# A change to a kernel

A Trainium2 kernel in raw Bass. Each change is traced through the code before it is run; then its result is given, and at the end why.

## The inputs

From the reference program:

~~~python
kernel_name = 'mk_flamingo_gated_d1_seqx_r2_793fd1'
~~~

The reference program's inputs, by name, type and shape:

~~~text
x: float32 [4, 1024, 1024]
ctx_1024: float32 [4, 1024, 512]
g_xattn: float32 [1]
g_ffn: float32 [1]
L0_xattn_in_proj_w: float32 [1024, 512]
L0_xattn_conv_w: float32 [1024, 4]
L0_xattn_conv_b: float32 [1024]
L0_xattn_x_proj_w: float32 [64, 1024]
L0_xattn_dt_proj_w: float32 [1024, 32]
L0_xattn_dt_proj_b: float32 [1024]
L0_xattn_A_log: float32 [1024, 16]
L0_xattn_D: float32 [1024]
L0_ffn_gate_w: float32 [32, 1024]
L0_ffn_gate_bias: float32 [32]
L0_ffn_w1: float32 [32, 1024, 512]
L0_ffn_w2: float32 [32, 512, 1024]
L0_ffn_w3: float32 [32, 1024, 512]
L0_ffn_shared_gate: float32 [1024, 1024]
L0_ffn_shared_up: float32 [1024, 1024]
L0_ffn_shared_down: float32 [1024, 1024]
~~~

## The kernel

This version passes the check below. Parts that the changes do not touch are left out, as marked.

~~~python
from contextlib import ExitStack
import concourse.bass as bass
from concourse import mybir
P = 128
B, L, DM = 4, 1024, 512
DI, NST, DR, DC = 1024, 16, 32, 4
H, F, FS = 1024, 512, 1024
NE, TOPK, NG, TG = 32, 4, 4, 2
CAP = 2 * (2 * 512 * TOPK // NE)
NT = B * L
SCALE, EPS = 2.0, 1e-5
ET = DI // P
KD = DM // P
KH = H // P
TT = NT // P
ST = NE * CAP // P
TPE = CAP // P
HB = 512
NEWTON = 4
ROOT = 3 + 3 * NEWTON
ROUTE = 27
# ... lines 22 to 26 left out
I32 = mybir.dt.int32
U32 = mybir.dt.uint32
AX = mybir.AxisListType.X
def after(eng, sem, value):
    if isinstance(value, int):
        if value > 0:
            eng.wait_ge(sem, value)
    else:
        assert value.min_val > 0
        eng.wait_ge(sem, value)
def turns(eng, n, body, last=False, first=1):
    for i in range(first):
        body(i)
    with eng.Fori(first, n - last) as i:
# ... lines 41 to 46 stand in the diff
    def start(self, turn):
        self.turn, self.n = turn, 0
    def end(self):
        assert self.n == self.per, (self.n, self.per)
    def then(self, ins, gate=None):
        ins.then_inc(self.sem, 1)
        self.n += 1
        self.eng.wait_ge(self.sem, self.turn * self.per + self.n)
        if gate is not None:
            self.eng.sem_inc(gate, 1)
def inverse_root(st, dve, y, var, tmp):
    st.then(dve.tensor_scalar(tmp[:, 0:1], var, EPS, None, ALU.add))
    st.then(dve.tensor_scalar(tmp[:, 1:2].bitcast(I32), tmp[:, 0:1].bitcast(I32), 1, None, ALU.arith_shift_right))
    st.then(dve.tensor_scalar(y.bitcast(I32), tmp[:, 1:2].bitcast(I32), -1.0, float(0x5F3759DF), ALU.mult, ALU.add))
    for _ in range(NEWTON):
        st.then(dve.scalar_tensor_tensor(out=tmp[:, 1:2], in0=y, scalar=y, in1=tmp[:, 0:1], op0=ALU.mult, op1=ALU.mult))
        st.then(dve.tensor_scalar(tmp[:, 1:2], tmp[:, 1:2], -0.5, 1.5, ALU.mult, ALU.add))
        st.then(dve.tensor_tensor(y, y, tmp[:, 1:2], ALU.mult))
# ... lines 65 to 71 stand in the diff
        conv_w = sb("conv_w", [P, ET, DC])
        conv_b = sb("conv_b", [P, ET])
        dt_b = sb("dt_b", [P, ET])
        a_neg = sb("a_neg", [P, ET, NST + 1])
        ctxT = sb("ctxT", [P, KD, L])
        xpad = sb("xpad", [P, 2, L + DC])
# ... lines 78 to 85 left out
        stats = sb("stats", [P, 12])
        mv = sb("mv", [P, 2])
        rstd = sb("rstd", [P, 2, 2])
        root = sb("root", [P, 2])
        psX = [ctx.enter_context(nc.psum_tensor(f"psX{i}", [P, L], F32)) for i in range(2)]
        psD = ctx.enter_context(nc.psum_tensor("psD", [DR + 2 * NST, L], F32))
        s_w = sem("p1_weights")
# ... lines 93 to 98 left out
        s_u = sem("p1_u_ready")
# ... lines 100 to 103 left out
        s_ln = sem("p1_ln_done")
# ... lines 105 to 114 left out
        s_ch = sem("p1_dve_steps")
# ... lines 116 to 119 left out
        block = ctx.enter_context(nc.Block())
# ... lines 121 to 248 left out
        def _(dve):
# ... lines 250 to 253 left out
            def batch(b):
                st.start(b)
                for et in range(ET):
# ... lines 257 to 278 left out
                    dve.scalar_tensor_tensor(out=c, in0=xpad[:, et % 2, DC - 1:DC - 1 + L],
                                             scalar=conv_w[:, et, DC - 1:DC], in1=c, op0=ALU.mult,
                                             op1=ALU.add).then_inc(s_conv, 1)
                for et in range(ET):
# ... lines 283 to 289 left out
                    dve.tensor_tensor(c, ebuf[:, et, :], c, ALU.subtract).then_inc(s_cor, 1)
                    if et >= 2:
                        after(dve, s_dl, b * ET + et - 1)
                        dve.tensor_tensor(ebuf[:, et - 2, :], rbuf[:, et - 2, :], u[:, et - 2, :],
                                          ALU.mult).then_inc(s_du, 1)
                for et in (ET - 2, ET - 1):
                    after(dve, s_dl, b * ET + et + 1)
                    dve.tensor_tensor(ebuf[:, et, :], rbuf[:, et, :], u[:, et, :], ALU.mult).then_inc(s_du, 1)
# ... lines 298 to 300 left out
        def _(pool):
            def batch(b):
                for et in range(ET):
                    after(pool, s_ln, b * ET + et + 1)
                    after(pool, s_cor, b * ET + et + 1)
                    pool.tensor_tensor(lbuf[:, et % 2, :], lbuf[:, et % 2, :], cbuf[:, et % 2, :], ALU.add).then_inc(s_lc, 1)
                    after(pool, s_lc, b * ET + et + 1)
                    pool.tensor_tensor(rbuf[:, et, :], rbuf[:, et, :], lbuf[:, et % 2, :], ALU.add).then_inc(s_dl, 1)
            turns(pool, B, batch)
# ... lines 310 to 316 stand in the diff
        gate = sb("gate2", [P, 1])
        bc = sb("bc", [P, NST, 2, L])
        ad = sb("ad", [P, 2, NST + 1])
        dl = sb("dl", [P, 2, L])
        du = sb("du", [P, 2, L])
# ... lines 322 to 329 left out
        psy = ctx.enter_context(nc.psum_tensor("psy", [P, L], F32))
        pst = ctx.enter_context(nc.psum_tensor("pst", [P, ET, P], F32))
        s_c = sem("p2_constants")
        s_gate = sem("p2_gate")
        s_bc = [sem(f"p2_bc_loaded{n}") for n in range(NST)]
# ... lines 335 to 347 left out
        block = ctx.enter_context(nc.Block())
        @block.sync
        def _(sp):
            def load(i, par):
                sp.dma_start(dl[:, par, :], dr["dl"][i]).then_inc(s_ld[par], 16)
                sp.dma_start(du[:, par, :], dr["du"][i]).then_inc(s_ld[par], 16)
                sp.dma_start(ad[:, par, :], dr["a"][i % ET]).then_inc(s_ld[par], 16)
                sp.dma_start(ut[:, par, :], dr["u"][i]).then_inc(s_ul[par], 16)
                sp.dma_start(sz[:, par, :], dr["sz"][i]).then_inc(s_ul[par], 16)
            def store(i, b, et):
                sp.dma_start(dr["x1"][b].rearrange("(t p) (e c) -> e p t c", p=P, c=P)[et],
                             xl[:, et % 2, :].rearrange("p (t c) -> p t c", c=P)).then_inc(s_xst[et % 2], 16)
# ... lines 360 to 387 left out
        def _(act):
            act.wait_ge(s_c, 32)
            act.activation(gate[:], gate[:], ACT.Tanh).then_inc(s_gate, 1)
            def pair(j):
                for par in range(2):
                    i = j * 2 + par
                    act.wait_ge(s_ld[par], j * 48 + 48)
                    for n in range(NST):
                        after(act, s_scan, i * NST + n - 1)
                        act.activation(da[n % 2][:, :], dl[:, par, :], ACT.Exp, scale=ad[:, par, n:n + 1]).then_inc(s_da, 1)
            turns(act, NU // 2, pair)
        @block.gpsimd
        def _(pool):
            def pair(j):
                for par in range(2):
                    i = j * 2 + par
                    pool.wait_ge(s_ld[par], j * 48 + 48)
                    for n in range(NST):
                        pool.wait_ge(s_bc[n], (j // (ET // 2)) * 16 + 16)
                        after(pool, s_scan, i * NST + n - 1)
                        pool.tensor_tensor(dbu[:, n % 2, :], du[:, par, :], bc[:, n, 0, :], ALU.mult).then_inc(s_dbu, 1)
            turns(pool, NU // 2, pair)
# ... lines 410 to 424 left out
            def residual(i, j, par):
                dve.wait_ge(s_xl[par], j * 16 + 16)
                dve.wait_ge(s_tr, i + 1)
                dve.tensor_tensor(xl[:, par, :], xl[:, par, :], pst[:, :, :].rearrange("p t c -> p (t c)"),
                                  ALU.add).then_inc(s_add, 1)
# ... lines 430 to 453 left out
        def _(pe):
            pe.wait_ge(s_c, 32)
            def spread(i):
                pe.wait_ge(s_t2, i + 1)
                after(pe, s_add, i)
                for t in range(L // P):
                    mm = pe.transpose(pst[:, t, :], yt[:, t * P:(t + 1) * P], ident[:])
                mm.then_inc(s_tr, 1)
            def pair(j):
                for par in range(2):
                    i = j * 2 + par
                    first = isinstance(j, int) and i == 0
                    for n in range(NST):
                        if n == 0:
                            after(pe, s_t1, i)
                        pe.wait_ge(s_hc, i * NST + n + 1)
                        for hb in range(2):
                            mm = pe.matmul(psy[:, hb * HB:(hb + 1) * HB], ident[:], hc[:, n % 2, hb * HB:(hb + 1) * HB],
                                           start=(n == 0), stop=(n == NST - 1))
                        mm.then_inc(s_ys, 1)
                        if n == 1 and not first:
# ... lines 475 to 730 stand in the diff
                scf = sc[:].rearrange("p g e -> p (g e)")
                st.then(dve.tensor_scalar(scores[:], th[:], 0.5, 0.5, ALU.mult, ALU.add))
                st.then(dve.tensor_tensor(scf, scores[:], bias[:], ALU.add), s_fence)
                for g in range(NG):
                    ins = dve.max(gm[:, g, :], sc[:, g, :])
# ... lines 736 to 752 left out
                dve.tensor_reduce(mask[:], oh[:].rearrange("p k e -> p e k"), AX, ALU.add).then_inc(s_mask, 1)
# ... lines 754 to 759 left out
            def queue(t, j, par):
                dve.wait_ge(s_pos, t + 1)
                dve.tensor_tensor(ow[:], oh[:], psR[:, NE:2 * NE].unsqueeze(1).to_broadcast([P, TOPK, NE]),
                                  ALU.mult).then_inc(s_posr, 1)
                dve.wait_ge(s_mask, t + 1)
                dve.wait_ge(s_posr, t + 1)
# ... lines 766 to 772 left out
                dve.tensor_copy(si[:, par, :], sf[:]).then_inc(s_slot, 1)
                dve.scalar_tensor_tensor(out=weights[:, bass.ds(t * TOPK, TOPK)], in0=pos[:], scalar=float(CAP), in1=w4[:],
                                         op0=ALU.is_lt, op1=ALU.mult)
                st.then(dve.tensor_copy(slots[:, bass.ds(t * TOPK, TOPK)], sf[:]))
                st.end()
            def pair(j):
# ... lines 779 to 806 stand in the diff
        raw = sb("raw", [P, 2, WN])
        wsp = sb("wsp", [P, WR, 2, WN], F32R)
        ident = sb("ident4", [P, P])
        ids = sb("ids", [P, IR], I32)
        xg = sb("xg", [P, TPE, H])
        xT = sb("xgT", [P, TPE, 2, KH, P], F32R)
        sg = sb("sg4", [P, TPE, F])
        hT = sb("hT4", [P, TPE, 2, KF, P], F32R)
        ob = sb("ob", [P, TPE, H])
        psG = [ps(f"psG4{t}", [P, F]) for t in range(TPE)]
        psU = [ps(f"psU4{t}", [P, F]) for t in range(TPE)]
        psO = [ps(f"psO4{t}", [P, HB]) for t in range(2)]
        psT = [ps(f"psT4{t}", [P, 4, P]) for t in range(2)]
        s_c = sem("p4_constants")
        s_raw = [sem(f"p4_matrix_loaded{i}") for i in range(2)]
# ... lines 822 to 824 left out
        s_whi = sem("p4_matrix_heads")
        s_wlo = sem("p4_matrix_rests")
# ... lines 827 to 829 left out
        s_g = sem("p4_gate_product")
        s_u = sem("p4_up_product")
        s_sg = sem("p4_silu")
        s_h = sem("p4_hidden")
        s_d = sem("p4_down_product")
        s_oa = sem("p4_out_first_half")
        s_ob = sem("p4_out_second_half")
        s_carry = sem("p4_pool_carry")
        block = ctx.enter_context(nc.Block())
# ... lines 839 to 921 left out
            def product(dst, lhs, rhs, done):
                for n, (l, r) in enumerate(zip(lhs, rhs)):
                    pe.matmul(dst, l[0], r[0], start=(n == 0), stop=False)
                    pe.matmul(dst, l[0], r[1], start=False, stop=False)
                    mm = pe.matmul(dst, l[1], r[0], start=False, stop=(n == len(lhs) - 1))
                mm.then_inc(done, 1)
# ... lines 928 to 1003 left out
        def _(dve):
# ... lines 1005 to 1007 left out
            def matrix_rest(e, j, x, m):
                c, slot = (3 * x + m) % 2, (3 * x + m) % WR
                dve.wait_ge(s_whi, 3 * e + m + 1)
                dve.tensor_tensor(wsp[:, slot, 1, :], raw[:, c, :], f32(wsp[:, slot, 0, :]), ALU.subtract).then_inc(s_wlo, 1)
            def out_half(e, t):
                dve.wait_ge(s_d, 4 * e + 2 * t + 2)
                after(dve, s_obst[t], e * 16)
                dve.tensor_copy(ob[:, t, HB:H], psO[1][:]).then_inc(s_ob, 1)
            def expert(e, j, x):
                last = isinstance(e, int) and e == NE - 1
# ... lines 1018 to 1021 left out
                for t in range(TPE):
                    dve.wait_ge(s_sg, TPE * e + t + 1)
                    dve.wait_ge(s_u, TPE * e + t + 1)
                    dve.tensor_tensor(sg[:, t, :], sg[:, t, :], psU[t][:], ALU.mult).then_inc(s_h, 1)
# ... lines 1026 to 1029 left out
                out_half(e, 1)
            for n in range(HEAD):
                rest("x", n // 2, n, n % 2, xT[:, n // 2, :, 4 * (n % 2):4 * (n % 2) + 4, :], None)
            matrix_rest(0, 0, 0, 0)
            matrix_rest(0, 0, 0, 1)
            turns(dve, NE // XT, four(expert), last=True)
# ... lines 1036 to 1042 stand in the diff
        si = sb("si5", [P, CR, TOPK], I32)
        s_zero = sem("p5_rows_zero")
        s_si = sem("p5_slots")
        s_y = [sem(f"p5_rows_gathered{i}") for i in range(CR)]
        s_ac = [sem(f"p5_acc_loaded{i}") for i in range(CR)]
        s_out = [sem(f"p5_out_stored{i}") for i in range(CR)]
        s_sum = sem("p5_sum_steps")
        s_carry = sem("p5_pool_carry")
        block = ctx.enter_context(nc.Block())
# ... lines 1052 to 1055 left out
                    body(j * CR + r, j, r)
            return turn
        @block.sync
        def _(sp):
            def tile(t, j, r):
                if not (isinstance(t, int) and t < 2):
# ... lines 1062 to 1068 stand in the diff
                sp.dma_start(o[t], ac[:, t % CR, :]).then_inc(s_out[t % CR], 16)
            for s in s_out:
                sp.wait_ge(s, 16 * TT // CR)
        @block.gpsimd
        def _(pool):
            pool.wait_ge(s_zero, CR)
            def tile(t, j, r):
                after(pool, s_sum, (j - 1) * CR * TOPK + (r + 1) * TOPK if not (isinstance(j, int) and j == 0) else 0)
                pool.tensor_copy(si[:, r, :], slots[:, bass.ds(t * TOPK, TOPK)]).then_inc(s_si, 1)
                pool.wait_ge(s_si, t + 1)
                pool.sem_inc(s_carry, 1)
                for k in range(TOPK):
                    pool.indirect_dma_start(y[:, r, k, :], None, dr["ob"],
                                            bass.IndirectOffsetOnAxis(ap=si[:, r, k:k + 1], axis=0),
                                            bounds_check=NE * CAP - 1, oob_is_err=False).then_inc(s_y[r], 16)
            turns(pool, TT // CR, group(tile))
        @block.vector
        def _(dve):
            for r in range(CR):
                dve.memset(y[:, r], 0.0).then_inc(s_zero, 1)
            def tile(t, j, r):
                dve.wait_ge(s_ac[r], j * 16 + 16)
                dve.wait_ge(s_y[r], j * 16 * TOPK + 16 * TOPK)
                for k in range(TOPK):
                    if k:
                        dve.wait_ge(s_sum, t * TOPK + k)
                    dve.scalar_tensor_tensor(out=ac[:, r, :], in0=y[:, r, k, :], scalar=weights[:, bass.ds(t * TOPK + k, 1)],
                                             in1=ac[:, r, :], op0=ALU.mult, op1=ALU.add).then_inc(s_sum, 1)
            turns(dve, TT // CR, group(tile))
def program(nc, io, out):
# ... lines 1099 to 1110 stand in the diff
           L0_xattn_dt_proj_w, L0_xattn_dt_proj_b, L0_xattn_A_log, L0_xattn_D, L0_ffn_gate_w, L0_ffn_gate_bias,
           L0_ffn_w1, L0_ffn_w2, L0_ffn_w3, L0_ffn_shared_gate, L0_ffn_shared_up, L0_ffn_shared_down):
    import numpy as np
    import concourse.bacc as bacc
    from concourse.bass_utils import run_bass_kernel_spmd
    per_tile = lambda v: np.ascontiguousarray(np.asarray(v).reshape(-1, P).T)
    t = lambda v: np.ascontiguousarray(np.asarray(v).T)
    arrays = dict(
# ... lines 1119 to 1122 left out
        ident=np.eye(P, dtype=np.float32), tri=np.triu(np.ones((P, P), np.float32), 1),
        iota=np.arange(NE, dtype=np.float32), lower=np.tril(np.ones((NG, NG), np.float32), -1).reshape(-1),
        tok=(np.arange(P)[:, None] + P * np.arange(2)[None, :]).astype(np.int32), gate_w=t(L0_ffn_gate_w),
        gate_b=np.asarray(L0_ffn_gate_bias), w1=np.asarray(L0_ffn_w1), w2=np.asarray(L0_ffn_w2), w3=np.asarray(L0_ffn_w3),
        w_sg=np.asarray(L0_ffn_shared_gate), w_su=np.asarray(L0_ffn_shared_up), w_sd=np.asarray(L0_ffn_shared_down))
    nc = bacc.Bacc("TRN2", target_bir_lowering=False, num_devices=1)
    io = {k: nc.dram_tensor("in_" + k, a.shape, mybir.dt.from_np(a.dtype), kind="ExternalInput").ap()
# ... lines 1130 to 1134 left out
~~~

## The check

Each version is built for the chip and then run in the instruction-level simulator with its race detector on. The run must end, and the outputs must be finite and agree with the reference within bounds. A version can fail by a data race, a semaphore race, a deadlock, NaN or inf, wrong values, a read of memory that it has not written, or a refusal by the build. The simulator fills memory that was never written with NaN and refuses most reads of bytes that still belong to an earlier tile.

## Change 1, to the kernel above

~~~diff
--- before.py
+++ after.py
@@ -41,6 +41,16 @@
         body(i)
     if last:
         body(n - 1)
+class Semaphores(list):
+    def __init__(self, nc, ctx):
+        self.nc = nc
+        ctx.callback(self.give_back)
+    def give_back(self):
+        self.nc.clear_and_free_semaphores(self)
+        self.nc.all_engine_barrier()
+    def __call__(self, name):
+        self.append(self.nc.alloc_semaphore(name))
+        return self[-1]
 class Steps:
     def __init__(self, eng, sem, per):
         self.eng, self.sem, self.per, self.n, self.turn = eng, sem, per, 0, 0
@@ -65,7 +75,7 @@
 def mamba_inputs(nc, io, dr):
     with ExitStack() as ctx:
         sb = lambda name, shape, dt=F32: ctx.enter_context(nc.sbuf_tensor(name, shape, dt))
-        sem = lambda name: ctx.enter_context(nc.semaphore(name))
+        sem = Semaphores(nc, ctx)
         w_in = sb("w_in", [P, KD, DI])
         w_x = sb("w_x", [P, ET, DR + 2 * NST])
         w_dt = sb("w_dt", [DR, DI])
@@ -310,7 +320,7 @@
 def selective_scan(nc, io, dr):
     with ExitStack() as ctx:
         sb = lambda name, shape, dt=F32: ctx.enter_context(nc.sbuf_tensor(name, shape, dt))
-        sem = lambda name: ctx.enter_context(nc.semaphore(name))
+        sem = Semaphores(nc, ctx)
         NU = B * ET
         HR = 4
         ident = sb("ident2", [P, P])
@@ -475,256 +485,294 @@
                             spread(i - 1)
             turns(pe, NU // 2, pair)
             spread(NU - 1)
-def route_and_shared(nc, io, dr, slots, weights):
+def shared_pass(nc, io, dr, part, slots, weights):
+    route = part == 0
     with ExitStack() as ctx:
-        sb = lambda name, shape, dt=F32: ctx.enter_context(nc.sbuf_tensor(name, shape, dt))
-        ps = lambda name, shape: ctx.enter_context(nc.psum_tensor(name, shape, F32))
-        sem = lambda name: ctx.enter_context(nc.semaphore(name))
+        nm = lambda name: f"{name}_s{part}"
+        sb = lambda name, shape, dt=F32: ctx.enter_context(nc.sbuf_tensor(nm(name), shape, dt))
+        ps = lambda name, shape: ctx.enter_context(nc.psum_tensor(nm(name), shape, F32))
+        named = Semaphores(nc, ctx)
+        sem = lambda name: named(nm(name))
         EG = NE // NG
-        FC = FS // HB
-        wg, wu = sb("wg", [P, KH, FS]), sb("wu", [P, KH, FS])
-        wd = sb("wd", [P, FS // P, H])
-        ident = sb("ident3", [P, P])
-        tri = sb("tri", [P, P])
-        ones = sb("ones3", [P, P])
-        iota = sb("iota", [P, NE])
-        lower = sb("lower", [P, NG, NG])
-        bias = sb("bias", [P, NE])
-        gw = sb("gw", [P, KH, NE])
-        gate = sb("gate3", [P, 1])
-        gate2 = sb("gate3_scaled", [P, 1])
-        tok = sb("tok", [P, 2], I32)
-        step = sb("token_step", [P, 1], I32)
-        zero = sb("zero_table", [P, NE * CAP // P], I32)
+        KF = HB // P
+        WN = KH * HB
+        raw = sb("raw", [P, 2, WN])
+        wsp = sb("wsp", [P, 3, 2, WN], F32R)
+        ident = sb("ident", [P, P])
+        gate = sb("gate", [P, 1])
         xt = sb("xt", [P, 2, H])
-        xn = sb("xn", [P, 2, H])
-        xT = sb("xT", [P, KH, P])
-        sg = sb("sg", [P, FC, HB])
-        hs = sb("hs", [P, FC, HB])
-        hT = sb("hT", [P, FS // P, P])
+        xn = sb("xn", [P, 2, H]) if route else xt
+        xT = sb("xT", [P, 2, 2, KH, P], F32R)
+        sg = sb("sg", [P, HB])
+        hT = sb("hT", [P, 2, KF, P], F32R)
         ac = sb("ac", [P, 2, H])
-        stats = sb("stats3", [P, 12])
-        mv = sb("mv3", [P, 2])
-        root = sb("root3", [P, 2])
-        rstd = sb("rstd3", [P, 1])
-        th = sb("th", [P, NE])
-        scores = sb("scores", [P, NE])
-        sc = sb("sc", [P, NG, EG])
-        gm = sb("gm", [P, NG, 8])
-        gs = sb("gs", [P, NG])
-        gt = sb("gt", [P, NG, NG])
-        eq = sb("eq", [P, NG, NG])
-        rank = sb("rank", [P, NG])
-        m8 = sb("m8", [P, 8])
-        i8 = sb("i8", [P, 8], U32)
-        idx = sb("idx", [P, TOPK])
-        oh = sb("oh", [P, TOPK, NE])
-        ow = sb("ow", [P, TOPK, NE])
-        mask = sb("mask", [P, NE])
-        run = sb("run", [P, NE])
-        w4 = sb("w4", [P, TOPK])
-        ws = sb("ws", [P, 2])
-        pos = sb("pos", [P, TOPK])
-        over = sb("over", [P, TOPK])
-        sf = sb("sf", [P, TOPK])
-        si = sb("si", [P, 2, TOPK], I32)
-        psG, psU, psR = ps("psG", [P, HB]), ps("psU", [P, HB]), ps("psR", [P, HB])
-        psO, psX, psH = ps("psO", [P, H]), ps("psXT", [P, KH, P]), ps("psH", [P, HB // P, P])
-        s_c = sem("p3_constants")
-        s_w = sem("p3_weights")
-        s_tanh = sem("p3_gate")
-        s_init = sem("p3_initialised")
-        s_tab = sem("p3_table_zero")
-        s_x = [sem(f"p3_x1_loaded{i}") for i in range(2)]
-        s_xnst = [sem(f"p3_xn_stored{i}") for i in range(2)]
-        s_acst = [sem(f"p3_acc_stored{i}") for i in range(2)]
-        s_sct = [sem(f"p3_tokens_scattered{i}") for i in range(2)]
-        s_tok = sem("p3_token_ids")
-        s_ch = sem("p3_dve_steps")
-        s_ln = sem("p3_norm_steps")
-        s_fence = sem("p3_dve_gate")
-        s_xn = sem("p3_xn")
-        s_xtr = sem("p3_xn_transposed")
-        s_xT = sem("p3_xT_copied")
-        s_lg = sem("p3_logits")
-        s_th = sem("p3_logits_tanh")
-        s_g = sem("p3_gate_product")
-        s_u = sem("p3_up_product")
-        s_sg = sem("p3_silu")
-        s_h = sem("p3_hidden")
-        s_htr = sem("p3_hidden_transposed")
-        s_hT = sem("p3_hT_copied")
-        s_d = sem("p3_down_product")
-        s_ac = sem("p3_acc")
-        s_mask = sem("p3_mask")
-        s_pos = sem("p3_positions")
-        s_posr = sem("p3_positions_read")
-        s_slot = sem("p3_slots")
-        s_carry = sem("p3_pool_carry")
+        psG, psU = ps("psG", [P, HB]), ps("psU", [P, HB])
+        psO, psX, psH = ps("psO", [P, H]), ps("psXT", [P, 2, 4, P]), ps("psH", [P, KF, P])
+        if route:
+            psR = ps("psR", [P, HB])
+            tri = sb("tri", [P, P])
+            ones = sb("ones", [P, P])
+            iota = sb("iota", [P, NE])
+            lower = sb("lower", [P, NG, NG])
+            bias = sb("bias", [P, NE])
+            gw = sb("gw", [P, KH, NE])
+            xTf = sb("xTf", [P, 2, KH, P])
+            gate2 = sb("gate_scaled", [P, 1])
+            tok = sb("tok", [P, 2], I32)
+            step = sb("token_step", [P, 1], I32)
+            zero = sb("zero_table", [P, NE * CAP // P], I32)
+            stats, mv, root, rstd = sb("stats", [P, 12]), sb("mv", [P, 2]), sb("root", [P, 2]), sb("rstd", [P, 1])
+            th, scores, sc = sb("th", [P, NE]), sb("scores", [P, NE]), sb("sc", [P, NG, EG])
+            gm, gs = sb("gm", [P, NG, 8]), sb("gs", [P, NG])
+            gt, eq, rank = sb("gt", [P, NG, NG]), sb("eq", [P, NG, NG]), sb("rank", [P, NG])
+            m8, i8, idx = sb("m8", [P, 8]), sb("i8", [P, 8], U32), sb("idx", [P, TOPK])
+            oh, ow = sb("oh", [P, TOPK, NE]), sb("ow", [P, TOPK, NE])
+            mask, run = sb("mask", [P, NE]), sb("run", [P, NE])
+            w4, ws = sb("w4", [P, TOPK]), sb("ws", [P, 2])
+            pos, over, sf = sb("pos", [P, TOPK]), sb("over", [P, TOPK]), sb("sf", [P, TOPK])
+            si = sb("si", [P, 2, TOPK], I32)
+        else:
+            x1t = sb("x1t", [P, 2, H])
+        NC = 8 if route else 2
+        s_c = sem("constants")
+        s_raw = [sem(f"matrix_loaded{i}") for i in range(2)]
+        s_whi, s_wlo = sem("matrix_heads"), sem("matrix_rests")
+        s_tanh = sem("gate_tanh")
+        s_x = [sem(f"x_loaded{i}") for i in range(2)]
+        s_acl = [sem(f"acc_loaded{i}") for i in range(2)]
+        s_xnst = [sem(f"xn_stored{i}") for i in range(2)]
+        s_acst = [sem(f"acc_stored{i}") for i in range(2)]
+        s_xn, s_xtr, s_xhi, s_xlo = sem("xn"), sem("x_transposed"), sem("x_heads"), sem("x_rests")
+        s_g, s_u, s_sg, s_h = sem("gate_product"), sem("up_product"), sem("silu"), sem("hidden")
+        s_htr, s_hhi, s_hlo = sem("hidden_transposed"), sem("hidden_heads"), sem("hidden_rests")
+        s_d, s_ac = sem("down_product"), sem("acc")
+        if route:
+            s_init, s_tab = sem("initialised"), sem("table_zero")
+            s_sct = [sem(f"tokens_scattered{i}") for i in range(2)]
+            s_tok, s_ch, s_ln, s_fence = sem("token_ids"), sem("dve_steps"), sem("norm_steps"), sem("dve_gate")
+            s_lg, s_th, s_mask, s_pos, s_posr = sem("logits"), sem("logits_tanh"), sem("mask"), sem("positions"), sem("pos_read")
+            s_slot, s_carry = sem("slots"), sem("pool_carry")
         block = ctx.enter_context(nc.Block())
         x1 = dr["x1"].rearrange("b (t p) h -> (b t) p h", p=P)
+        xnd = dr["xn"].rearrange("(t p) h -> t p h", p=P)
         def split(j, par):
             t = j * 2 + par
             return t, isinstance(t, int) and t == 0, isinstance(t, int) and t == TT - 1
         @block.sync
         def _(sp):
-            for dst, src in ((ident[:], io["ident"]), (tri[:], io["tri"]), (iota[:], io["iota"].partition_broadcast(P)),
-                             (lower[:].rearrange("p a b -> p (a b)"), io["lower"].partition_broadcast(P)),
-                             (bias[:], io["gate_b"].partition_broadcast(P)), (tok[:], io["tok"]),
-                             (gw[:], io["gate_w"].rearrange("(k p) e -> p k e", p=P)),
-                             (gate[:], io["g_f"].partition_broadcast(P))):
+            consts = [(ident[:], io["ident"]), (gate[:], io["g_f"].partition_broadcast(P))]
+            if route:
+                consts += [(tri[:], io["tri"]), (iota[:], io["iota"].partition_broadcast(P)),
+                           (lower[:].rearrange("p a b -> p (a b)"), io["lower"].partition_broadcast(P)),
+                           (bias[:], io["gate_b"].partition_broadcast(P)), (tok[:], io["tok"]),
+                           (gw[:], io["gate_w"].rearrange("(k p) e -> p k e", p=P))]
+            for dst, src in consts:
                 sp.dma_start(dst, src).then_inc(s_c, 16)
-            sp.dma_start(xt[:, 0, :], x1[0]).then_inc(s_x[0], 16)
-            for dst, src in ((wg, io["w_sg"]), (wu, io["w_su"]), (wd, io["w_sd"])):
-                sp.dma_start(dst[:], src.rearrange("(k p) f -> p k f", p=P)).then_inc(s_w, 16)
-            sp.wait_ge(s_init, 1)
-            sp.dma_start(dr["tab"].rearrange("(p s) o -> p (s o)", p=P), zero[:]).then_inc(s_tab, 16)
+            def load(t, par):
+                sp.dma_start(xt[:, par, :], x1[t] if route else xnd[t]).then_inc(s_x[par], 16)
+            def store(t, par):
+                sp.dma_start(dr["acc"][t] if route else dr["acc2"][t], ac[:, par, :]).then_inc(s_acst[par], 16)
+            load(0, 0)
+            cols = slice(part * HB, (part + 1) * HB)
+            for m, src in enumerate((io["w_sg"][:, cols], io["w_su"][:, cols], io["w_sd"][cols, :])):
+                if m == 2:
+                    sp.wait_ge(s_wlo, 1)
+                sp.dma_start(raw[:, m % 2, :].rearrange("p (k f) -> p k f", k=KF if m == 2 else KH),
+                             src.rearrange("(k p) f -> p k f", p=P)).then_inc(s_raw[m % 2], 16)
+            if route:
+                sp.wait_ge(s_init, 1)
+                sp.dma_start(dr["tab"].rearrange("(p s) o -> p (s o)", p=P), zero[:]).then_inc(s_tab, 16)
             def pair(j):
                 for par in range(2):
                     t, first, last = split(j, par)
-                    after(sp, s_ac, t)
                     if not last:
-                        sp.dma_start(xt[:, 1 - par, :], x1[t + 1]).then_inc(s_x[1 - par], 16)
+                        after(sp, s_xn if route else s_xtr, t)
+                        load(t + 1, 1 - par)
+                    if route:
+                        sp.wait_ge(s_xn, t + 1)
+                        sp.dma_start(xnd[t], xn[:, par, :]).then_inc(s_xnst[par], 16)
                     if not first:
-                        sp.dma_start(dr["acc"][t - 1], ac[:, 1 - par, :]).then_inc(s_acst[1 - par], 16)
-                    sp.wait_ge(s_xn, t + 1)
-                    sp.dma_start(dr["xn"].rearrange("(t p) h -> t p h", p=P)[t], xn[:, par, :]).then_inc(s_xnst[par], 16)
+                        sp.wait_ge(s_ac, t)
+                        store(t - 1, 1 - par)
+                    if not route:
+                        after(sp, s_acst[par], j * 16)
+                        sp.dma_start(ac[:, par, :], dr["acc"][t]).then_inc(s_acl[par], 16)
+                        sp.dma_start(x1t[:, par, :], x1[t]).then_inc(s_acl[par], 16)
             turns(sp, TT // 2, pair, last=True)
             sp.wait_ge(s_ac, TT)
-            sp.dma_start(dr["acc"][TT - 1], ac[:, 1, :]).then_inc(s_acst[1], 16)
-            for s in (*s_xnst, *s_acst):
+            store(TT - 1, 1)
+            for s in (*(s_xnst if route else ()), *s_acst):
                 sp.wait_ge(s, 16 * TT // 2)
-        @block.gpsimd
-        def _(pool):
-            pool.memset(ones[:], 1.0)
-            pool.memset(run[:], 0.0)
-            pool.memset(step[:], 2 * P)
-            pool.memset(zero[:], 0).then_inc(s_init, 1)
-            pool.wait_ge(s_tab, 16)
-            pool.wait_ge(s_c, 128)
+        if route:
+            @block.gpsimd
+            def _(pool):
+                pool.memset(ones[:], 1.0)
+                pool.memset(run[:], 0.0)
+                pool.memset(step[:], 2 * P)
+                pool.memset(zero[:], 0).then_inc(s_init, 1)
+                pool.wait_ge(s_tab, 16)
+                pool.wait_ge(s_c, 16 * NC)
+                def pair(j):
+                    for par in range(2):
+                        t, first, last = split(j, par)
+                        if not (isinstance(j, int) and j == 0):
+                            pool.wait_ge(s_sct[par], j * 16 * TOPK)
+                            pool.tensor_tensor(tok[:, par:par + 1], tok[:, par:par + 1], step[:], ALU.add).then_inc(s_tok, 1)
+                            pool.wait_ge(s_tok, t - 1)
+                        pool.wait_ge(s_slot, t + 1)
+                        pool.sem_inc(s_carry, 1)
+                        for k in range(TOPK):
+                            pool.indirect_dma_start(dr["tab"], bass.IndirectOffsetOnAxis(ap=si[:, par, k:k + 1], axis=0),
+                                                    tok[:, par:par + 1], None, bounds_check=NE * CAP - 1,
+                                                    oob_is_err=False).then_inc(s_sct[par], 16)
+                turns(pool, TT // 2, pair)
+                for s in s_sct:
+                    pool.wait_ge(s, 16 * TOPK * TT // 2)
+        @block.tensor
+        def _(pe):
+            pe.wait_ge(s_c, 16 * NC)
+            if route:
+                pe.wait_ge(s_init, 1)
+            def x_transpose(t, par, j):
+                if route:
+                    pe.wait_ge(s_xn, t + 1)
+                else:
+                    pe.wait_ge(s_x[par], j * 16 + 16)
+                after(pe, s_xlo, 2 * t)
+                for k in range(KH):
+                    mm = pe.transpose(psX[:, k // 4, k % 4, :], xn[:, par, k * P:(k + 1) * P], ident[:])
+                mm.then_inc(s_xtr, 1)
+            def product(dst, lhs, rhs, done):
+                for n, (l, r) in enumerate(zip(lhs, rhs)):
+                    pe.matmul(dst, l[0], r[0], start=(n == 0), stop=False)
+                    pe.matmul(dst, l[0], r[1], start=False, stop=False)
+                    mm = pe.matmul(dst, l[1], r[0], start=False, stop=(n == len(lhs) - 1))
+                if done is not None:
+                    mm.then_inc(done, 1)
+            def up(dst, m, par, done):
+                product(dst[:], [[xT[:, par, c, k, :] for c in range(2)] for k in range(KH)],
+                        [[wsp[:, m, c, k * HB:(k + 1) * HB] for c in range(2)] for k in range(KH)], done)
+            def down(t):
+                pe.wait_ge(s_hlo, t + 1)
+                after(pe, s_ac, t)
+                for hb in range(H // HB):
+                    product(psO[:, hb * HB:(hb + 1) * HB], [[hT[:, c, k, :] for c in range(2)] for k in range(KF)],
+                            [[wsp[:, 2, c, k * H + hb * HB:k * H + (hb + 1) * HB] for c in range(2)] for k in range(KF)],
+                            s_d if hb else None)
             def pair(j):
                 for par in range(2):
                     t, first, last = split(j, par)
-                    if not (isinstance(j, int) and j == 0):
-                        pool.wait_ge(s_sct[par], j * 16 * TOPK)
-                        pool.tensor_tensor(tok[:, par:par + 1], tok[:, par:par + 1], step[:], ALU.add).then_inc(s_tok, 1)
-                        pool.wait_ge(s_tok, t - 1)
-                    pool.wait_ge(s_slot, t + 1)
-                    pool.sem_inc(s_carry, 1)
-                    for k in range(TOPK):
-                        pool.indirect_dma_start(dr["tab"], bass.IndirectOffsetOnAxis(ap=si[:, par, k:k + 1], axis=0),
-                                                tok[:, par:par + 1], None, bounds_check=NE * CAP - 1,
-                                                oob_is_err=False).then_inc(s_sct[par], 16)
-            turns(pool, TT // 2, pair)
-            for s in s_sct:
-                pool.wait_ge(s, 16 * TOPK * TT // 2)
-        @block.tensor
-        def _(pe):
-            pe.wait_ge(s_c, 128)
-            pe.wait_ge(s_init, 1)
-            def x_transpose(t, par):
-                pe.wait_ge(s_xn, t + 1)
-                after(pe, s_xT, 2 * t)
-                for k in range(KH):
-                    mm = pe.transpose(psX[:, k, :], xn[:, par, k * P:(k + 1) * P], ident[:])
-                mm.then_inc(s_xtr, 1)
-            def product(dst, w, c, done):
-                for k in range(KH):
-                    mm = pe.matmul(dst[:], xT[:, k, :], w[:, k, c * HB:(c + 1) * HB], start=(k == 0), stop=(k == KH - 1))
-                mm.then_inc(done, 1)
-            def h_transpose(t, c):
-                pe.wait_ge(s_h, FC * t + c + 1)
-                after(pe, s_hT, FC * t + c)
-                for k in range(HB // P):
-                    mm = pe.transpose(psH[:, k, :], hs[:, c, k * P:(k + 1) * P], ident[:])
-                mm.then_inc(s_htr, 1)
-            def tile(t, par, last):
-                pe.wait_ge(s_xT, 2 * t + 2)
-                after(pe, s_posr, t)
-                for k in range(KH):
-                    mm = pe.matmul(psR[:, 0:NE], xT[:, k, :], gw[:, k, :], start=(k == 0), stop=(k == KH - 1))
-                mm.then_inc(s_lg, 1)
-                if isinstance(t, int) and t == 0:
-                    pe.wait_ge(s_w, 48)
-                for c in range(FC):
-                    after(pe, s_sg, FC * t + c)
-                    product(psG, wg, c, s_g)
-                    if c:
-                        h_transpose(t, c - 1)
-                    after(pe, s_h, FC * t + c)
-                    product(psU, wu, c, s_u)
-                pe.wait_ge(s_mask, t + 1)
-                pe.matmul(psR[:, NE:2 * NE], tri[:], mask[:], start=True, stop=False)
-                pe.matmul(psR[:, NE:2 * NE], ones[:], run[:], start=False, stop=True).then_inc(s_pos, 1)
-                if not last:
-                    x_transpose(t + 1, 1 - par)
-                h_transpose(t, FC - 1)
-                pe.wait_ge(s_hT, FC * t + FC)
-                after(pe, s_ac, t)
-                for hb in range(H // HB):
-                    for k in range(FS // P):
-                        mm = pe.matmul(psO[:, hb * HB:(hb + 1) * HB], hT[:, k, :], wd[:, k, hb * HB:(hb + 1) * HB],
-                                       start=(k == 0), stop=(k == FS // P - 1))
-                mm.then_inc(s_d, 1)
+                    pe.wait_ge(s_xlo, 2 * t + 2)
+                    if route:
+                        after(pe, s_posr, t)
+                        for k in range(KH):
+                            mm = pe.matmul(psR[:, 0:NE], xTf[:, par, k, :], gw[:, k, :], start=(k == 0), stop=(k == KH - 1))
+                        mm.then_inc(s_lg, 1)
+                    if first:
+                        pe.wait_ge(s_wlo, 3)
+                    after(pe, s_sg, t)
+                    up(psG, 0, par, s_g)
+                    if not first:
+                        down(t - 1)
+                    if not last:
+                        x_transpose(t + 1, 1 - par, j + par)
+                    after(pe, s_h, t)
+                    up(psU, 1, par, s_u)
+                    if route:
+                        pe.wait_ge(s_mask, t + 1)
+                        pe.matmul(psR[:, NE:2 * NE], tri[:], mask[:], start=True, stop=False)
+                        pe.matmul(psR[:, NE:2 * NE], ones[:], run[:], start=False, stop=True).then_inc(s_pos, 1)
+                    pe.wait_ge(s_h, t + 1)
+                    after(pe, s_hlo, t)
+                    for k in range(KF):
+                        mm = pe.transpose(psH[:, k, :], sg[:, k * P:(k + 1) * P], ident[:])
+                    mm.then_inc(s_htr, 1)
+            x_transpose(0, 0, 0)
+            turns(pe, TT // 2, pair, last=True)
+            down(TT - 1)
+        @block.scalar
+        def _(act):
+            act.wait_ge(s_c, 16 * NC)
+            act.activation(gate[:], gate[:], ACT.Tanh).then_inc(s_tanh, 1)
+            def x_head(t, par):
+                act.wait_ge(s_xtr, t + 1)
+                after(act, s_u, t - 1)
+                for hb in range(2):
+                    ks = slice(4 * hb, 4 * hb + 4)
+                    act.activation(xT[:, par, 0, ks, :], psX[:, hb], ACT.Copy).then_inc(s_xhi, 1)
+                    if route:
+                        act.activation(xTf[:, par, ks, :], psX[:, hb], ACT.Copy).then_inc(s_xhi, 1)
             def pair(j):
                 for par in range(2):
                     t, first, last = split(j, par)
-                    tile(t, par, last)
-            x_transpose(0, 0)
-            turns(pe, TT // 2, pair, last=True)
-        @block.scalar
-        def _(act):
-            act.wait_ge(s_c, 128)
-            act.activation(gate[:], gate[:], ACT.Tanh).then_inc(s_tanh, 1)
-            def x_copy(t):
-                act.wait_ge(s_xtr, t + 1)
-                after(act, s_u, FC * t)
-                for hb in range(2):
-                    act.activation(xT[:, 4 * hb:4 * hb + 4, :], psX[:, 4 * hb:4 * hb + 4, :], ACT.Copy).then_inc(s_xT, 1)
-            def h_copy(t, c):
-                act.wait_ge(s_htr, FC * t + c + 1)
-                after(act, s_d, t)
-                act.activation(hT[:, 4 * c:4 * c + 4, :], psH[:, :, :], ACT.Copy).then_inc(s_hT, 1)
-            def pair(j):
-                for par in range(2):
-                    t, first, last = split(j, par)
-                    act.wait_ge(s_lg, t + 1)
-                    after(act, s_ch, t * ROUTE)
-                    act.activation(th[:], psR[:, 0:NE], ACT.Tanh, scale=0.5).then_inc(s_th, 1)
-                    for c in range(FC):
-                        act.wait_ge(s_g, FC * t + c + 1)
-                        after(act, s_h, FC * (t - 1) + c + 1 if not first else 0)
-                        act.activation(sg[:, c, :], psG[:], ACT.Silu).then_inc(s_sg, 1)
-                        if c:
-                            h_copy(t, c - 1)
+                    if route:
+                        act.wait_ge(s_lg, t + 1)
+                        after(act, s_ch, t * ROUTE)
+                        act.activation(th[:], psR[:, 0:NE], ACT.Tanh, scale=0.5).then_inc(s_th, 1)
+                    act.wait_ge(s_g, t + 1)
+                    after(act, s_htr, t)
+                    act.activation(sg[:], psG[:], ACT.Silu).then_inc(s_sg, 1)
+                    if not first and route:
+                        scaled_out(t - 1, j - (par == 0), 1 - par)
                     if not last:
-                        x_copy(t + 1)
-                    h_copy(t, FC - 1)
-            x_copy(0)
-            turns(act, TT // 2, pair, last=True)
+                        x_head(t + 1, 1 - par)
+                    act.wait_ge(s_htr, t + 1)
+                    after(act, s_d, t)
+                    act.activation(hT[:, 0], psH[:], ACT.Copy).then_inc(s_hhi, 1)
+            def scaled_out(t, j, par):
+                act.wait_ge(s_d, t + 1)
+                after(act, s_acst[par], j * 16)
+                act.activation(ac[:, par, :], psO[:], ACT.Copy, scale=gate[:, 0:1]).then_inc(s_ac, 1)
+            x_head(0, 0)
+            for m in range(3):
+                act.wait_ge(s_raw[m % 2], 16 * (m // 2 + 1))
+                act.activation(wsp[:, m, 0, :], raw[:, m % 2, :], ACT.Copy).then_inc(s_whi, 1)
+            act.wait_ge(s_tanh, 1)
+            turns(act, TT // 2, pair, last=True, first=2)
+            if route:
+                scaled_out(TT - 1, TT // 2 - 1, 1)
         @block.vector
         def _(dve):
-            st = Steps(dve, s_ch, ROUTE)
-            ln = Steps(dve, s_ln, ROOT + 2)
-            def norm(t, par, first):
+            f32 = lambda ap: ap.bitcast(F32)
+            XH = 4 if route else 2
+            def x_rest(t, par):
+                for hb in range(2):
+                    ks = slice(4 * hb, 4 * hb + 4)
+                    dve.wait_ge(s_xhi, XH * t + XH // 2 * (hb + 1))
+                    dve.tensor_tensor(xT[:, par, 1, ks, :], psX[:, hb], f32(xT[:, par, 0, ks, :]), ALU.subtract)\
+                        .then_inc(s_xlo, 1)
+            def h_rest(t):
+                dve.wait_ge(s_hhi, t + 1)
+                dve.tensor_tensor(hT[:, 1], psH[:], f32(hT[:, 0]), ALU.subtract).then_inc(s_hlo, 1)
+            def multiply(t):
+                dve.wait_ge(s_sg, t + 1)
+                dve.wait_ge(s_u, t + 1)
+                dve.tensor_tensor(sg[:], sg[:], psU[:], ALU.mult).then_inc(s_h, 1)
+            def add_halves(t, j, par):
+                dve.wait_ge(s_d, t + 1)
+                dve.wait_ge(s_acl[par], j * 32 + 32)
+                dve.scalar_tensor_tensor(out=x1t[:, par, :], in0=psO[:], scalar=gate[:, 0:1], in1=x1t[:, par, :],
+                                         op0=ALU.mult, op1=ALU.add).then_inc(s_xn, 1)
+                dve.wait_ge(s_xn, t + 1)
+                dve.tensor_tensor(ac[:, par, :], ac[:, par, :], x1t[:, par, :], ALU.add).then_inc(s_ac, 1)
+            dve.wait_ge(s_c, 16 * NC)
+            dve.wait_ge(s_tanh, 1)
+            if route:
+                st = Steps(dve, s_ch, ROUTE)
+                ln = Steps(dve, s_ln, ROOT + 2)
+            def norm(t, j, par):
                 ln.start(t)
                 after(dve, s_xn, t)
-                dve.wait_ge(s_x[par], (t // 2) * 16 + 16)
+                dve.wait_ge(s_x[par], j * 16 + 16)
                 dve.bn_stats(stats[:, 0:6], xt[:, par, 0:HB])
                 ln.then(dve.bn_stats(stats[:, 6:12], xt[:, par, HB:H]), s_fence)
                 ln.then(dve.bn_aggr(mv[:], stats[:]))
                 inverse_root(ln, dve, rstd[:], mv[:, 1:2], root)
-                if not first:
-                    dve.wait_ge(s_xtr, t - 1)
-                    dve.wait_ge(s_xnst[par], (t // 2) * 16)
-                ins = dve.tensor_scalar(xn[:, par, :], xt[:, par, :], mv[:, 0:1], rstd[:], ALU.subtract, ALU.mult)
-                ins.then_inc(s_xn, 1)
+                after(dve, s_xtr, t - 1)
+                after(dve, s_xnst[par], j * 16)
+                dve.tensor_scalar(xn[:, par, :], xt[:, par, :], mv[:, 0:1], rstd[:], ALU.subtract,
+                                  ALU.mult).then_inc(s_xn, 1)
                 ln.end()
-            def residual(t, par):
-                dve.wait_ge(s_d, t + 1)
-                after(dve, s_acst[par], (t // 2) * 16)
-                dve.scalar_tensor_tensor(out=ac[:, par, :], in0=psO[:], scalar=gate[:, 0:1], in1=xt[:, par, :],
-                                         op0=ALU.mult, op1=ALU.add).then_inc(s_ac, 1)
             def choose(t):
                 st.start(t)
                 dve.wait_ge(s_th, t + 1)
@@ -779,28 +827,35 @@
                 for par in range(2):
                     t, first, last = split(j, par)
                     if not first:
-                        residual(t - 1, 1 - par)
+                        h_rest(t - 1)
+                    if route:
+                        if not last:
+                            norm(t + 1, j + par, 1 - par)
+                        choose(t)
+                    elif not first:
+                        add_halves(t - 1, j - (par == 0), 1 - par)
                     if not last:
-                        norm(t + 1, 1 - par, first)
-                    choose(t)
-                    for c in range(FC):
-                        dve.wait_ge(s_sg, FC * t + c + 1)
-                        dve.wait_ge(s_u, FC * t + c + 1)
-                        after(dve, s_htr, FC * (t - 1) + c + 1 if not first else 0)
-                        dve.tensor_tensor(hs[:, c, :], sg[:, c, :], psU[:], ALU.mult).then_inc(s_h, 1)
-                    queue(t, j, par)
-            dve.wait_ge(s_c, 128)
-            dve.wait_ge(s_tanh, 1)
-            dve.wait_ge(s_init, 1)
-            dve.tensor_scalar(gate2[:], gate[:], SCALE, None, ALU.mult)
-            norm(0, 0, True)
-            turns(dve, TT // 2, pair, last=True, first=2)
-            residual(TT - 1, 1)
+                        x_rest(t + 1, 1 - par)
+                    multiply(t)
+                    if route:
+                        queue(t, j, par)
+            if route:
+                dve.wait_ge(s_init, 1)
+                dve.tensor_scalar(gate2[:], gate[:], SCALE, None, ALU.mult)
+                norm(0, 0, 0)
+            x_rest(0, 0)
+            for m in range(3):
+                dve.wait_ge(s_whi, m + 1)
+                dve.tensor_tensor(wsp[:, m, 1, :], raw[:, m % 2, :], f32(wsp[:, m, 0, :]), ALU.subtract).then_inc(s_wlo, 1)
+            turns(dve, TT // 2, pair, last=True)
+            h_rest(TT - 1)
+            if not route:
+                add_halves(TT - 1, TT // 2 - 1, 1)
 def experts(nc, io, dr):
     with ExitStack() as ctx:
         sb = lambda name, shape, dt=F32: ctx.enter_context(nc.sbuf_tensor(name, shape, dt))
         ps = lambda name, shape: ctx.enter_context(nc.psum_tensor(name, shape, F32))
-        sem = lambda name: ctx.enter_context(nc.semaphore(name))
+        sem = Semaphores(nc, ctx)
         KF = F // P
         WN = KH * F
         IR, WR, XT = 4, 4, 4
@@ -1036,7 +1091,7 @@
 def combine(nc, io, dr, out, slots, weights):
     with ExitStack() as ctx:
         sb = lambda name, shape, dt=F32: ctx.enter_context(nc.sbuf_tensor(name, shape, dt))
-        sem = lambda name: ctx.enter_context(nc.semaphore(name))
+        sem = Semaphores(nc, ctx)
         CR = 4
         y = sb("y", [P, CR, TOPK, H])
         ac = sb("ac5", [P, CR, H])
@@ -1062,7 +1117,7 @@
                     sp.wait_ge(s_sum, (t - 2) * TOPK + TOPK)
                     sp.dma_start(o[t - 2], ac[:, (r - 2) % CR, :]).then_inc(s_out[(r - 2) % CR], 16)
                 after(sp, s_out[r], j * 16)
-                sp.dma_start(ac[:, r, :], dr["acc"][t]).then_inc(s_ac[r], 16)
+                sp.dma_start(ac[:, r, :], dr["acc2"][t]).then_inc(s_ac[r], 16)
             turns(sp, TT // CR, group(tile))
             for t in (TT - 2, TT - 1):
                 sp.wait_ge(s_sum, t * TOPK + TOPK)
@@ -1099,12 +1154,13 @@
     dt = lambda name, shape, t=F32: nc.dram_tensor(name, shape, t, kind="Internal").ap()
     dr = {k: dt("scratch_" + k, s) for k, s in dict(
         a=(ET, P, NST + 1), x1=(B, L, H), u=(B * ET, P, L), dl=(B * ET, P, L), du=(B * ET, P, L), sz=(B * ET, P, L),
-        bc=(B, NST, 2, L), xn=(NT, H), acc=(TT, P, H), ob=(NE * CAP, H)).items()}
+        bc=(B, NST, 2, L), xn=(NT, H), acc=(TT, P, H), acc2=(TT, P, H), ob=(NE * CAP, H)).items()}
     dr["tab"] = dt("scratch_tab", (NE * CAP, 1), I32)
     mamba_inputs(nc, io, dr)
     selective_scan(nc, io, dr)
     with (nc.sbuf_tensor("slots", [P, TT * TOPK], I32) as slots, nc.sbuf_tensor("weights", [P, TT * TOPK], F32) as weights):
-        route_and_shared(nc, io, dr, slots, weights)
+        shared_pass(nc, io, dr, 0, slots, weights)
+        shared_pass(nc, io, dr, 1, slots, weights)
         experts(nc, io, dr)
         combine(nc, io, dr, out, slots, weights)
 def kernel(x, ctx_1024, g_xattn, g_ffn, L0_xattn_in_proj_w, L0_xattn_conv_w, L0_xattn_conv_b, L0_xattn_x_proj_w,
~~~

### Trace

1. The hunks, in order.
- `Semaphores` is added: it allocates with `alloc_semaphore`, and its callback clears and frees the list, then runs `all_engine_barrier`. It replaces the `sem` lambdas in every phase.
- `route_and_shared` becomes `shared_pass(part)`, run for part 0 (routing plus half the hidden columns) and part 1 (the other half). New buffers are `raw`, `wsp`, split `xT`, `xTf`, `hT`, `x1t`; `hs` goes. New semaphores are `s_raw`, `s_whi`, `s_wlo`, `s_xhi`, `s_xlo`, `s_hhi`, `s_hlo`, `s_acl`.
- The vector `pair` is reordered, and its `turns` drops `first=2`.
- `combine` loads `acc2`; `program` declares it and calls both parts.

2. Space. For part 0, in KiB per partition: `raw` 32, `wsp` 3·2·4096·4 = 96, `xt` 8, `xn` 8, `xT` 16, `xTf` 8, `sg` 2, `hT` 4, `ac` 8, so 182. The small tables add less than 10, against about 208 usable. PSUM banks are psG 1, psU 1, psO 2, psX 2, psH 1, psR 1: exactly 8. Part 1 uses 7.

3. Weights. Is `raw[0]` overwritten too early by matrix 2? Sync runs `sp.wait_ge(s_wlo, 1)`; that increment comes from the vector subtract of matrix 0, which itself waited `s_whi` 1, so both readers are finished. ScalarE then waits `s_raw[0]` at 16·(2//2+1) = 32. The shape [512,1024] with k=4 gives 4096 elements, equal to WN. PE waits `s_wlo` 3 on the first tile. No cycle: matrix 0 needs nothing from matrix 2.

4. Constants: part 0 lists 2+6 = 8 loads, `16 * NC` = 128; part 1 has 2 loads and 32. Both totals agree.

5. `psX` and `xT`, part 0. ScalarE issues head0, f0, head1, f1, so `s_xhi` rises by 4 per tile. `x_rest` waits 4t+2 for bank 0 and 4t+4 for bank 1, so VectorE never reads a bank ScalarE still reads; the Trainium skill's PSUM page calls even two reads of one bank by two engines a collision. In part 1 the waits are 2t+1 and 2t+2, one head per bank. `x_transpose(t)` waits `s_xlo` 2t, the end of `x_rest(t-1)`.

6. Can `x_head(t)` overwrite `xT[par]` while tile t-2 is being multiplied? `after(act, s_u, t - 1)` needs the up product of t-2; matmuls complete in program order, so the psR and psG products of t-2 are over as well. For t=0 and 1 the value is -1 or 0 and is skipped; t=2 waits 1. `x_rest` inherits this through `s_xhi`.

7. `sg` and `psH`. The removed `after(dve, s_htr, ...)` guarded `hs`; now VectorE writes `sg` in place. Silu of t waits `s_htr` t, so PE has finished transposing t-1. `multiply(t)` waits `s_sg` and `s_u` at t+1. PE's next psG write waits `s_sg` t, its psU write waits `s_h` t. The transpose into `psH` waits `s_hlo` t, and `h_rest` follows `s_hhi`, so ScalarE is out of that bank. `hT[:,0]` is written after `s_d` t, when `down(t-1)` is complete.

8. `psO`. `down(t)` waits `s_ac` t. In part 0 that is `scaled_out(t-1)`; in part 1 it is the second operation of `add_halves(t-1)`, which follows the read of `psO`. The first tile needs no wait.

9. Norm indexes. `norm(t+1, j+par, 1-par)`: t=0 gives tile 1, j 0, par 1; t=1 gives tile 2, j 1, par 0, waiting `s_x[0]` 32, `s_xnst[0]` 16 and `s_xtr` 1. All name the tile two back. Sync's reload of `xt[1-par]` waits `s_xn` t, the end of norm(t-1). Steps are 2+15 = ROOT+2, and `rstd` is protected by `after(dve, s_xn, t)`.

10. `after` asserts a positive minimum. Does a loop body reach zero? On ScalarE `scaled_out(t-1, j-(par==0), ...)` would reach 0 at j=1, but that call has `first=2`; the loop starts at j=2 with 16. On VectorE from j=1, norm's smallest values are 16 for `s_xnst` and 2 for `s_xtr`; `add_halves` has no `after`. The residual that needed the second peeled turn is removed. The hidden lines of `choose` and `queue` are unseen.

11. psR. Logits of t wait `s_posr` t, after queue(t-1) read the positions, which follows the tanh read through choose. The position matmul waits `s_mask` t+1, after the tanh of t. The bank is never shared at one time.

12. Does part 0 lock? In turn t PE does logits, G(t), `down(t-1)`, transpose(t+1), U(t), positions, psH. `down(t-1)` needs `h_rest(t-1)`, first in VectorE's turn. Transpose(t+1) needs norm(t+1), next there, whose load sync issued before its `s_ac` wait. Choose needs tanh(t), early on ScalarE. `x_rest(t+1)` needs `x_head(t+1)`, which follows `scaled_out(t-1)`, fed by `down(t-1)`. `multiply` needs U(t), which waits only `s_h` t. Positions need choose. Queue comes last and releases the next logits. No circle. On the last tile the prefetches drop out on every queue, and `h_rest(31)`, `down(31)`, `scaled_out(31)` remain.

13. Part 1 flow. Sync loads `xt[1-par]` after `s_xtr` t, then waits `s_ac` t, stores t-1, waits `s_acst[par]` 16j and loads `ac` and `x1t`. Two DMAs share `s_acl[par]`, but VectorE waits the full 32j+32, and the next pair on that parity is issued only after `s_ac` passes the earlier tile; partial counts cannot satisfy it. `add_halves(t-1)` needs `down(t-1)` and loads issued one turn before: no circle. Its second instruction waits `s_xn`, which closes the same-engine read of `x1t`.

14. Between parts: part 1 reads `xn` and `acc`. Sync of part 0 waits both `s_xnst` and `s_acst` at 256 = 16 stores per parity, so the data has landed before its queue reaches the block's end. Values: part 0 stores gate·half; part 1 adds gate·half and x1, into `acc2`, which `combine` reads. The sum matches the old residual.

15. Clearing. The callback is registered first, so it runs after the block has closed, and the barrier after the clear holds back new increments. In the shared pass each DMA semaphore was waited to its final count in the printed code. How block exit orders engines before the clear is builder behaviour not printed; the SBUF reuse between phases leans on the same ordering.

16. Operands: `psX - f32(xT)` and `psH - f32(hT)` take one PSUM input; F32R appears on both sides of each split product; GpSimd touches no PSUM.

17. No fault follows from the printed lines. The riskiest new access is VectorE reading `psX` beside ScalarE's double copy, closed by `dve.wait_ge(s_xhi, XH * t + XH // 2 * (hb + 1))`. The version is expected to pass; the remaining doubt lies in the semaphore clear and the unseen routing lines.

Verdict before the run: it passes the check (chance of passing: 80 in 100).

### Result

The version passed the check.

## Why change 1 passed

A near version failed with a semaphore race:

~~~text
SemaphoreRace: SP (I-2367) increments semaphore 100:p2_constants from 0 to 16 but is not ordered after Pool (I-2363), which cleared it: on hardware the increment may land before that and be discarded.
~~~

From that version to this one:

~~~diff
--- before.py
+++ after.py
@@ -45,5 +45,8 @@
     def __init__(self, nc, ctx):
         self.nc = nc
-        ctx.callback(nc.clear_and_free_semaphores, self)
+        ctx.callback(self.give_back)
+    def give_back(self):
+        self.nc.clear_and_free_semaphores(self)
+        self.nc.all_engine_barrier()
     def __call__(self, name):
         self.append(self.nc.alloc_semaphore(name))
~~~

The riskiest place is the handover of semaphores between phases. The semaphores in each phase's `Semaphores` list are cleared and freed by a callback when its `ExitStack` closes, and the next phase allocates again, so a number just cleared can be given to a new name at once. In this version `give_back` runs `self.nc.clear_and_free_semaphores(self)` and then `self.nc.all_engine_barrier()`. The barrier makes every engine's next-phase instructions follow the clear.

The near version registered only `nc.clear_and_free_semaphores` as the callback, with no barrier after it. Its message names the pair: Pool (I-2363) cleared semaphore 100, and SP (I-2367) raised `p2_constants` from 0 to 16 without being ordered after that clear. `p2_constants` is `s_c` of `selective_scan`, the phase straight after `mamba_inputs`. The opening lines of that sync queue are not printed, but the message reports that nothing ordered SP's increment after Pool's clear. The message states the rule: an increment not ordered after the clear may land before it and be discarded. The difference, one line replaced by four that put the barrier behind the clear, removes that race.

Inside the new shared pass, the waits on `s_xhi`, `s_hlo`, `s_ac` and `s_acl` keep PSUM and buffer reuse ordered. A simulator pass does not show how the chip behaves; a chip run was not run.

The trace in hindsight. Step 15 decided it: it says the callback clears after the block has closed and that "the barrier after the clear holds back new increments", which is exactly the line the near version lacked. It left open how block exit orders engines before the clear, since that is not printed; the pass settles that doubt for the simulator only. Steps 10 and 12 rested partly on the left-out lines of `choose` and `queue`. Recounted: 182 KiB in step 2, 8 PSUM banks, 128 and 32 for the constants, and 256 per store semaphore all agree with the code. One sentence of step 9 is loose: "All name the tile two back" does not hold for `s_x[0]` at 32, which is the load of tile 2 itself; only the `s_xnst[0]` and `s_xtr` waits name tile 0.

To carry over. When semaphores are cleared and freed between phases so that their numbers are reused, check that every engine is held behind the clear, for instance by a barrier placed after it, before the next phase's first increment.
